# A change to a kernel

A Trainium2 kernel in Tile for eight cores. Each change is traced through the code before it is run; then its result is given, and at the end why.

## The inputs

From the reference program:

~~~python
kernel_name = 'mk_cond_seq_d2_seqx_r2_f1f0e5'
~~~

The reference program's inputs, by name, type and shape, before any split over the cores:

~~~text
x: bfloat16 [4, 1024, 576]
cond_1152: bfloat16 [4, 576]
L0_cond_W_qkv: bfloat16 [576, 1728]
L0_cond_b_qkv: bfloat16 [1728]
L0_cond_W_proj: bfloat16 [576, 576]
L0_cond_b_proj: bfloat16 [576]
L0_cond_W_fc1: bfloat16 [576, 2304]
L0_cond_b_fc1: bfloat16 [2304]
L0_cond_W_fc2: bfloat16 [2304, 576]
L0_cond_b_fc2: bfloat16 [576]
L0_cond_W_ada: bfloat16 [576, 3456]
L0_cond_b_ada: bfloat16 [3456]
L1_cond_P: bfloat16 [576, 64]
L1_cond_W: bfloat16 [2016, 576]
L1_cond_b: bfloat16 [2016]
~~~

## The kernel

This version passes the check below.

~~~python
import numpy as np
import concourse.bass as bass
import concourse.tile as tile
from concourse import mybir
from concourse.kernels.custom_comms.operand import DstId, remote_transfer
from concourse.libnrt import (
    TRN2_NUM_CORES_PER_NODE as NODE,
    PhysicalAddress,
    get_dma_mask_from_physical,
    logical_to_physical_core_id,
)
BF = mybir.dt.bfloat16
F32 = mybir.dt.float32
I32 = mybir.dt.int32
ACT = mybir.ActivationFunctionType
ALU = mybir.AluOpType
AX = mybir.AxisListType
C = 576
H = 16
D = 36
FF = 2304
T = 512
NT = 4
KT = 5
GROUPS = [list(range(8))]
KS = [(k * 128, min(128, C - k * 128)) for k in range(KT)]
def partner_table(node_id_4):
    phys_of = [logical_to_physical_core_id(lg, node_id_4, trn_type="TRN2") for lg in range(NODE)]
    t = {}
    for lg, ps in enumerate(phys_of):
        r = lg % 8
        pd = phys_of[lg - r + (r ^ 1)]
        t[ps] = (pd, get_dma_mask_from_physical(ps, pd))
    return t
PARTNER = [partner_table(0), partner_table(1)]
ALIKE = PARTNER[0] == PARTNER[1]
def partner_of(arm):
    return PARTNER[arm.node_id_4 & 1][arm.pa.phys]
def input_shard_spec():
    return {"x": (("core_a", "core_b"), "hbm", None)}
def kernel(tc, ins, outs):
    nc = tc.nc
    out = outs[0]
    x = ins["x"]
    cond = ins["cond_1152"]
    Wqkv, bqkv = ins["L0_cond_W_qkv"], ins["L0_cond_b_qkv"]
    Wproj, bproj = ins["L0_cond_W_proj"], ins["L0_cond_b_proj"]
    Wfc1, bfc1 = ins["L0_cond_W_fc1"], ins["L0_cond_b_fc1"]
    Wfc2, bfc2 = ins["L0_cond_W_fc2"], ins["L0_cond_b_fc2"]
    Wada, bada = ins["L0_cond_W_ada"], ins["L0_cond_b_ada"]
    P_in, W1, b1 = ins["L1_cond_P"], ins["L1_cond_W"], ins["L1_cond_b"]
    n = 64
    eye = np.eye(128, dtype=np.float32)
    su = np.triu(np.ones((n, n), np.float32), 1)
    consts = np.zeros((128, 128 + 64 * 2), np.float32)
    consts[:, :128] = eye
    consts[:n, 128:192] = su
    consts[:n, 192:256] = su.T
    ctab = nc.inline_tensor(consts, "ctab")
    ii = np.arange(n)
    idx = (ii * (n - 1) - ii * (ii - 1) // 2 - ii).astype(np.int32)[:, None]
    itab = nc.inline_tensor(idx, "itab")
    import contextlib
    es = contextlib.ExitStack()
    with es:
        cst = es.enter_context(tc.sbuf_pool(name="cst", bufs=1))
        wrk = es.enter_context(tc.sbuf_pool(name="wrk", bufs=2))
        psS = es.enter_context(tc.psum_pool(name="psS", bufs=2))
        psO = es.enter_context(tc.psum_pool(name="psO", bufs=2))
        psM = es.enter_context(tc.psum_pool(name="psM", bufs=2))
        def mm(o, l, r, start, stop, **kw):
            nc.tensor.matmul(o, l, r, start=start, stop=stop, **kw)
        pid = nc.sync.partition_id()
        ada = cst.tile([64, 8, 7], F32, name="ada")
        Araw = cst.tile([126, 8, 2], F32, name="Araw")
        QK = cst.tile([128, 2, 8, T], BF, name="QK", tag="big")
        KP = cst.tile([128, 8, T], BF, name="KP")
        QT, KO = QK[:, 0], QK[:, 1]
        VP = cst.tile([128, NT, H, 37], BF, name="VP")
        es_cc = es.enter_context(contextlib.ExitStack())
        cc = es_cc.enter_context(tc.collective(replica_groups=GROUPS, shared_outs=[ada[:], Araw[:], KP[:], VP[:]], sems=8))
        next_sem = iter(cc.sems)
        zeros = {}
        def zt(name, groups):
            t_ = cst.tile([128, groups, 64], F32, name=name)
            nc.gpsimd.memset(t_[:], 0.0)
            return t_
        warm = cst.tile([1, 1], F32, name="warm")
        nc.vector.memset(warm[:], 0.0)
        apid = nc.scalar.partition_id()
        c_sb = cst.tile([4, C], BF, name="c_sb")
        nc.sync.dma_start(out=c_sb[:], in_=cond[:, :])
        x_sb = cst.tile([128, NT, C], BF, name="x_sb")
        xr = x[:, :, :].flatten().rearrange("(t p c) -> p t c", p=128, c=C)
        cf = cst.tile([128, 256], F32, name="cf")
        nc.sync.dma_start(out=cf[:], in_=ctab[:, :])
        for t in range(0, NT, 2):
            nc.sync.dma_start(out=x_sb[:, t:t + 2, :], in_=xr[:, t:t + 2, :])
        Wa = cst.tile([128, KT, 448], BF, name="Wa")
        aoff = nc.s_assert_within(apid * 448 - (apid // 7) * 128, 0, 3008,
                                  skip_runtime_bounds_check_because="the index is in 0..7, so the start is 448 * index or, for index 7, 3008")
        nc.scalar.dma_start(out=Wa[:, 0:4, :], in_=Wada[0:512, bass.ds(aoff, 448)].rearrange("(k p) c -> p k c", p=128))
        nc.scalar.dma_start(out=Wa[0:64, 4, :], in_=Wada[512:576, bass.ds(aoff, 448)])
        nc.scalar.dma_start(out=Wa[64:65, 4, :], in_=bada[:].rearrange("(o c) -> o c", o=1)[:, bass.ds(aoff, 448)])
        P_sb = cst.tile([128, KT, 64], BF, name="P_sb")
        nc.sync.dma_start(out=P_sb[:, 0:4, :], in_=P_in[0:512, :].rearrange("(k p) c -> p k c", p=128))
        nc.sync.dma_start(out=P_sb[0:64, 4, :], in_=P_in[512:576, :])
        def load_w(name, W, b, cols, eng):
            w = cst.tile([128, KT, cols], BF, name=name, tag=name)
            eng.dma_start(out=w[:, 0:4, :], in_=W[0:512, :].rearrange("(k p) c -> p k c", p=128))
            eng.dma_start(out=w[0:64, 4, :], in_=W[512:576, :])
            eng.dma_start(out=w[64:65, 4, :], in_=b[:].rearrange("(o c) -> o c", o=1))
            return w
        Wq = load_w("Wq", Wqkv, bqkv, 3 * C, nc.sync)
        Wv = cst.tile([126, 2, C], BF, name="Wv")
        nc.sync.dma_start(out=Wv[:], in_=W1[bass.ds(pid * 252, 252), :].rearrange("(m p) c -> p m c", p=126))
        WvT = cst.tile([128, KT, 252], BF, name="WvT")
        nc.sync.dma_start(out=WvT[64:65, 4, :], in_=b1[:].rearrange("(o c) -> o c", o=1)[:, bass.ds(pid * 252, 252)])
        idx_sb = cst.tile([64, 1], I32, name="idx_sb")
        nc.sync.dma_start(out=idx_sb[:], in_=itab[:, :])
        Wp = load_w("Wp", Wproj, bproj, C, nc.sync)
        W1s = load_w("W1s", Wfc1, bfc1, FF, nc.sync)
        W2s = cst.tile([128, 18, C], BF, name="W2s")
        nc.sync.dma_start(out=W2s[:], in_=Wfc2[:, :].rearrange("(k p) c -> p k c", p=128))
        b2b = cst.tile([128, C], BF, name="b2b")
        nc.sync.dma_start(out=b2b[:], in_=bfc2[:].partition_broadcast(128))
        idb = cst.tile([128, 128], BF, name="idb")
        nc.vector.tensor_copy(idb[:], cf[:, 0:128])
        idf = cf[0:64, 0:64]
        MU = cf[0:64, 128:192]
        ML = cf[0:64, 192:256]
        nc.scalar.activation(warm[:], warm[:], ACT.Exp)
        psT = psM.tile([128, KT, 4], BF, name="psT", tag="M")
        for k, (k0, kn) in enumerate(KS):
            nc.tensor.transpose(psT[0:kn, k, :], c_sb[:, k0:k0 + kn], idb[0:4, 0:4])
        cT = cst.tile([128, KT, 4], F32, name="cT")
        eT = cst.tile([128, KT, 4], F32, name="eT")
        nc.vector.memset(cT[:, 4, :], 0.0)
        nc.vector.tensor_copy(cT[:, 0:4, :], psT[:, 0:4, :])
        nc.vector.tensor_copy(cT[0:64, 4, :], psT[0:64, 4, :])
        nc.scalar.activation(eT[:], cT[:], ACT.Exp, scale=-1.0)
        nc.vector.tensor_scalar(eT[:], eT[:], 1.0, None, op0=ALU.add)
        nc.vector.reciprocal(eT[:], eT[:])
        sT = cst.tile([128, KT, 4, 2], BF, name="sT")
        for d in range(2):
            nc.vector.tensor_tensor(sT[:, :, :, d], eT[:], cT[:], op=ALU.mult)
        nc.vector.memset(sT[64:65, 4, :, :], 1.0)
        psA = psM.tile([64, 7, 8], F32, name="psA", tag="M")
        for m in range(7):
            for k in range(KT):
                kn = 128 if k < 4 else 65
                mm(psA[:, m, :], Wa[0:kn, k, m * 64:(m + 1) * 64], sT[0:kn, k].rearrange("p a b -> p (a b)"), k == 0, k == KT - 1)
        ada_src = cst.tile([64, 8, 7], F32, name="ada_src")
        nc.vector.tensor_copy(ada_src[:].rearrange("p s m -> p m s"), psA[:])
        rv = next(next_sem)
        inc = cc.remote_dma_broadcast_einops(ada[:], ada_src[:], remote_sem=rv, rearrange="R p S m -> S p R m")
        cc.wait_inc(rv, inc, acquire=[ada[:]])
        adaf = ada[:].rearrange("p r m -> p (r m)")
        mod = cst.tile([128, 6, KT], F32, name="mod")
        for s in range(6):
            for par in range(2):
                nb = 5 - par
                b0 = 9 * s + par
                dst = mod[64 * par:64 * par + 64, s, 0:nb]
                cols = [b if b < 49 else b + 2 for b in range(b0, b0 + 2 * nb, 2)]
                runs = []
                for i, cidx in enumerate(cols):
                    if runs and cidx == runs[-1][1][-1] + 2:
                        runs[-1][1].append(cidx)
                    else:
                        runs.append((i, [cidx]))
                for i0, rr in runs:
                    addc = 1.0 if s in (1, 4) else 0.0
                    nc.vector.tensor_scalar(mod[64 * par:64 * par + 64, s, i0:i0 + len(rr)],
                                            adaf[:, rr[0]:rr[-1] + 1:2], addc, None, op0=ALU.add)
        mhalf = cst.tile([128, 4], F32, name="mhalf")
        nc.gpsimd.memset(mhalf[:], -0.5)
        def norm(srcs, dsts):
            m = len(srcs)
            mv = wrk.tile([128, 4, 2], F32, name="mv")
            for i, src in enumerate(srcs):
                st = wrk.tile([128, 2, 6], F32, name="st", bufs=4)
                for q in range(2):
                    nc.vector.bn_stats(st[:, q, :], src[:, q * 288:(q + 1) * 288])
                nc.vector.bn_aggr(mv[:, i, :], st[:])
            rs = wrk.tile([128, 4], F32, name="rs")
            ve = wrk.tile([128, 4], F32, name="ve")
            nc.vector.tensor_scalar(ve[:, 0:m], mv[:, 0:m, 1], 1e-6, None, op0=ALU.add)
            nc.gpsimd.tensor_tensor(rs[:, 0:m], ve[:, 0:m], mhalf[:, 0:m], op=ALU.pow)
            for i, (src, dst) in enumerate(zip(srcs, dsts)):
                nc.vector.tensor_scalar(dst, src, mv[:, i, 0:1], rs[:, i:i + 1], op0=ALU.subtract, op1=ALU.mult)
        def to_feat(src, dst, sec, tiles, k, use_act):
            k0, kn = KS[k]
            lo, n = tiles[0] * 128, len(tiles) * 128
            ps = psM.tile([128, n], BF, name="psF", tag="M")
            for i, t in enumerate(tiles):
                nc.tensor.transpose(ps[0:kn, i * 128:(i + 1) * 128], src[:, t, k0:k0 + kn], idb[:])
            d = dst[0:kn, k, lo:lo + n]
            if sec is None:
                if use_act:
                    nc.scalar.copy(d, ps[0:kn, :])
                else:
                    nc.vector.tensor_copy(d, ps[0:kn, :])
            elif use_act:
                nc.scalar.activation(d, ps[0:kn, :], ACT.Identity, bias=mod[0:kn, sec, k:k + 1], scale=mod[0:kn, sec + 1, k:k + 1])
            else:
                nc.vector.tensor_scalar(d, ps[0:kn, :], mod[0:kn, sec + 1, k:k + 1], mod[0:kn, sec, k:k + 1], op0=ALU.mult, op1=ALU.add)
        xn = cst.tile([128, NT, C], BF, name="xn", tag="xn")
        for hf in range(2):
            ts = (2 * hf, 2 * hf + 1)
            norm([x_sb[:, t, :] for t in ts], [xn[:, t, :] for t in ts])
        kp = [128, 128, 128, 128, 65]
        sh = {}
        def small(rows=64, cols=64, name="sm", bufs=3):
            return wrk.tile([rows, cols], F32, name=name, bufs=bufs)
        def zt2(name, groups):
            return [zt(name + str(i), groups) for i in range(2)]
        G = zt("G", 2)
        Wcs = zt2("Wc", 3)
        t1 = zt("t1", 1)
        Fl, Fu, Yt = zt("Fl", 2), zt("Fu", 1), zt("Yt", 2)
        P1t = zt("P1t", 2)
        Lts, Ubs = zt2("Lt", 2), zt2("Ub", 2)
        An, Exs, X2s = zt("An", 2), zt2("Ex", 1), zt2("X2", 3)
        def sq(pool_tag, name, groups=1):
            return psM.tile([128, groups, 64], F32, name=name, tag="M")
        def qr_gen():
            psg = psM.tile([64, 64], F32, name="psg", tag="M")
            for k, (k0, kn) in enumerate(KS):
                mm(psg[:], P_sb[0:kn, k, :], P_sb[0:kn, k, :], k == 0, k == KT - 1)
            nc.vector.tensor_copy(G[0:64, 0, :], psg[:])
            dscr = small(name="dscr")
            dia = cst.tile([64, 1], F32, name="dia")
            nc.vector.tensor_tensor(dscr[:], G[0:64, 0, :], idf, op=ALU.mult)
            nc.vector.reduce_sum(dia[:], dscr[:], axis=AX.X)
            nc.vector.tensor_scalar(dia[:], dia[:], 1e-30, None, op0=ALU.max)
            nc.gpsimd.tensor_tensor(dia[:], dia[:], mhalf[0:64, 0:1], op=ALU.pow)
            cur = 0
            for j in range(2):
                nc.vector.tensor_scalar(Wcs[0][0:64, j, :], idf, dia[:, 0:1], None, op0=ALU.mult)
            MLh = cst.tile([64, 64], F32, name="MLh")
            MUh = cst.tile([64, 64], F32, name="MUh")
            idh = cst.tile([64, 64], F32, name="idh")
            nc.vector.tensor_scalar(idh[:], idf, 0.5, None, op0=ALU.mult)
            nc.vector.tensor_tensor(MLh[:], ML, idh[:], op=ALU.add)
            nc.vector.tensor_tensor(MUh[:], MU, idh[:], op=ALU.add)
            yield
            for it in range(5):
                Wc = Wcs[cur]
                ps1 = sq("M", "ps1")
                mm(ps1[:], G[:], Wc[:, 1, :], True, True)
                nc.vector.tensor_copy(t1[0:64, 0, :], ps1[0:64, 0, :])
                yield
                ps2 = sq("M", "ps2")
                mm(ps2[:], Wc[:, 1:3, :], t1[:, 0, :], True, True)
                E = small(name="E")
                nc.vector.tensor_tensor(E[:], ps2[0:64, 0, :], idf, op=ALU.subtract)
                nc.vector.tensor_tensor(Fl[0:64, 0, :], E[:], MLh[:], op=ALU.mult)
                nc.vector.tensor_tensor(Fu[0:64, 0, :], E[:], MUh[:], op=ALU.mult)
                Yp = small(name="Yp")
                nc.vector.tensor_tensor(Yp[:], idf, Fu[0:64, 0, :], op=ALU.subtract)
                yield
                ps3 = sq("M", "ps3")
                mm(ps3[:], Fl[:], Fu[:, 0, :], True, True)
                nc.vector.tensor_tensor(Yt[0:64, 0, :], Yp[:], ps3[0:64, 0, :], op=ALU.add)
                yield
                ps4 = sq("M", "ps4", 2)
                mm(ps4[:, 0, :], Yt[:], Wc[:, 0, :], True, True)
                mm(ps4[:, 1, :], Wc[:, 0:2, :], Yt[:, 0, :], True, True)
                cur ^= 1
                nc.vector.tensor_copy(Wcs[cur][0:64, 0:2, :], ps4[0:64])
                yield
            Wc = Wcs[cur]
            sh["newton"] = True
            P1f = cst.tile([64, 64], F32, name="P1f")
            nc.vector.tensor_copy(P1f[:], P_sb[0:64, 0, :])
            pst = psM.tile([64, 64], F32, name="pst", tag="M")
            nc.tensor.transpose(pst[:], P1f[:], idf)
            nc.vector.tensor_copy(P1t[0:64, 0, :], pst[:])
            yield
            psq = sq("M", "psq", 2)
            mm(psq[:, 0, :], P1t[:], Wc[:, 1, :], True, True)
            mm(psq[:, 1, :], Wc[:, 1:3, :], P1t[:, 0, :], True, True)
            Qq = cst.tile([64, 2, 64], F32, name="Qq")
            nc.vector.tensor_copy(Qq[:], psq[0:64])
            yield
            rec_u = None
            NSW = 10
            for it in range(NSW):
                Lt, Ub = Lts[it % 2], Ubs[it % 2]
                Ln_, Un = Lts[(it + 1) % 2], Ubs[(it + 1) % 2]
                if it == 0:
                    Rz = Qq
                else:
                    Rz = wrk.tile([64, 2, 64], F32, name="Rz")
                    psc = sq("M", "psc", 2)
                    mm(psc[:, 0, :], Lt[:], Ub[:, 0, :], True, True)
                    mm(psc[:, 1, :], Ub[:], Lt[:, 0, :], True, True)
                    nc.vector.tensor_tensor(Rz[:], Qq[:], psc[0:64], op=ALU.subtract)
                yield
                ds = small(name="ds")
                dq = wrk.tile([64, 1], F32, name="dq")
                nc.vector.tensor_tensor(ds[:], Rz[:, 0, :], idf, op=ALU.mult)
                nc.vector.reduce_sum(dq[:], ds[:], axis=AX.X)
                sg = wrk.tile([64, 1], F32, name="sg", bufs=4)
                nc.vector.tensor_scalar(sg[:], dq[:], 0.0, 0.5, op0=ALU.is_ge, op1=ALU.subtract)
                ud = wrk.tile([64, 1], F32, name="ud", bufs=4)
                nc.vector.tensor_scalar(ud[:], sg[:], 2.0, dq[:, 0:1], op0=ALU.mult, op1=ALU.add)
                if it < NSW - 1:
                    tu = small(name="tu")
                    nc.vector.tensor_tensor(tu[:], Rz[:, 0, :], MU, op=ALU.mult)
                    nc.vector.scalar_tensor_tensor(Un[0:64, 0, :], idf, ud[:, 0:1], tu[:], op0=ALU.mult, op1=ALU.add)
                    rec_n = wrk.tile([64, 1], F32, name="rec_u", bufs=3)
                    nc.vector.reciprocal(rec_n[:], ud[:])
                    if rec_u is None:
                        rec_u = rec_n
                    tl = small(name="tl")
                    nc.vector.tensor_tensor(tl[:], Rz[:, 1, :], MU, op=ALU.mult)
                    if it == 0:
                        nc.vector.tensor_scalar(Ln_[0:64, 0, :], tl[:], rec_u[:, 0:1], None, op0=ALU.mult)
                    else:
                        nc.vector.scalar_tensor_tensor(Ln_[0:64, 0, :], tl[:], rec_u[:, 0:1], Lt[0:64, 0, :], op0=ALU.mult, op1=ALU.add)
                    rec_u = rec_n
                    yield
            sgn = cst.tile([64, 1], F32, name="sgn")
            nc.vector.tensor_scalar(sgn[:], sg[:], -2.0, None, op0=ALU.mult)
            Ws = cst.tile([64, 64], F32, name="Ws")
            nc.vector.tensor_scalar(Ws[:], Wc[0:64, 0, :], sgn[:, 0:1], None, op0=ALU.mult)
            psw = psM.tile([64, 64], F32, name="psw", tag="M")
            nc.tensor.transpose(psw[:], Ws[:], idf)
            WsT = cst.tile([64, 64], BF, name="WsT")
            nc.vector.tensor_copy(WsT[:], psw[:])
            yield
            PT = cst.tile([64, C], BF, name="PT")
            ps = psM.tile([64, C], BF, name="psP", tag="M")
            for k, (k0, kn) in enumerate(KS):
                nc.tensor.transpose(ps[:, k0:k0 + kn], P_sb[0:kn, k, :], idb[0:kn, 0:kn])
            nc.vector.tensor_copy(PT[:], ps[:])
            yield
            U = cst.tile([128, KT, 64], BF, name="U")
            ps = psM.tile([128, KT, 64], F32, name="psU", tag="M")
            for k, (k0, kn) in enumerate(KS):
                mm(ps[0:kn, k, :], PT[:, k0:k0 + kn], WsT[:], True, True)
            nc.vector.tensor_copy(U[:, 0:4, :], ps[:, 0:4, :])
            nc.vector.tensor_copy(U[0:64, 4, :], ps[0:64, 4, :])
            sh["U"] = U
            yield
            UT = cst.tile([64, C], BF, name="UT")
            for h in range(2):
                ps = psM.tile([64, 288], F32, name="psUT", tag="M")
                mm(ps[:], WsT[:], PT[:, 288 * h:288 * h + 288], True, True)
                nc.vector.tensor_copy(UT[:, 288 * h:288 * h + 288], ps[:])
                yield
            sh["UT"] = UT
            yield
        def rot_gen():
            for k, (k0, kn) in enumerate(KS):
                ps = psM.tile([128, 252], BF, name="psW", tag="M")
                for m in range(2):
                    nc.tensor.transpose(ps[0:kn, m * 126:m * 126 + 126], Wv[:, m, k0:k0 + kn], idb[0:126, 0:126])
                nc.vector.tensor_copy(WvT[0:kn, k], ps[0:kn])
                yield
            psv = psM.tile([126, 2, 8], F32, name="psv", tag="M")
            for m in range(2):
                for k in range(KT):
                    mm(psv[:, m, :], WvT[0:kp[k], k, m * 126:m * 126 + 126], sT[0:kp[k], k].rearrange("p a b -> p (a b)"), k == 0, k == KT - 1)
            v_src = cst.tile([126, 8, 2], F32, name="v_src")
            nc.vector.tensor_copy(v_src[:].rearrange("p s m -> p m s"), psv[:])
            inc = cc.remote_dma_broadcast_einops(Araw[:], v_src[:], remote_sem=sem_v, rearrange="R p S m -> S p R m")
            cc.wait_inc(sem_v, inc, acquire=[Araw[:]])
            yield
            yield
            yield
            psvt = psM.tile([16, 126], F32, name="psvt", tag="M")
            nc.tensor.transpose(psvt[:], Araw[:].rearrange("p r m -> p (r m)"), cf[0:126, 0:126])
            vt = cst.tile([16, 126], F32, name="vt")
            nc.vector.tensor_copy(vt[:], psvt[:])
            vd = nc.dram_tensor("vd", [2016], F32)
            nc.sync.dma_start(out=vd[:].rearrange("(a b) -> a b", b=126), in_=vt[:])
            Aup = cst.tile([64, 64], F32, name="Aup")
            nc.vector.memset(Aup[:, 0:1], 0.0)
            nc.gpsimd.indirect_dma_start(out=Aup[:, 1:64], out_offset=None, in_=vd[:].rearrange("(n o) -> n o", o=1),
                                         in_offset=bass.IndirectOffsetOnAxis(ap=idx_sb[:, 0:1], axis=0))
            nc.vector.tensor_tensor(Aup[:], Aup[:], MU, op=ALU.mult)
            for _ in range(6):
                yield
            psa = psM.tile([64, 64], F32, name="psa", tag="M")
            nc.tensor.transpose(psa[:], Aup[:], idf)
            SQ = 6
            DEG = 8
            Ad = small(name="Ad")
            nc.vector.tensor_tensor(Ad[:], psa[:], Aup[:], op=ALU.subtract)
            nc.vector.tensor_scalar(An[0:64, 0, :], Ad[:], 2.0 ** -SQ, None, op0=ALU.mult)
            nc.vector.scalar_tensor_tensor(Exs[0][0:64, 0, :], An[0:64, 0, :], -1.0 / DEG, idf, op0=ALU.mult, op1=ALU.add)
            cur = 0
            yield
            for d in range(DEG - 1, 0, -1):
                ps = sq("M", "pse")
                mm(ps[:], An[:], Exs[cur][:, 0, :], True, True)
                cur ^= 1
                nc.vector.scalar_tensor_tensor(Exs[cur][0:64, 0, :], ps[0:64, 0, :], 1.0 / d, idf, op0=ALU.mult, op1=ALU.add)
                yield
            E = Exs[cur]
            ps = psM.tile([64, 64], F32, name="pset", tag="M")
            nc.tensor.transpose(ps[:], E[0:64, 0, :], idf)
            nc.vector.tensor_copy(X2s[0][0:64, 0, :], E[0:64, 0, :])
            nc.vector.tensor_copy(X2s[0][0:64, 1, :], ps[:])
            yield
            for s in range(SQ):
                X2, Xn = X2s[s % 2], X2s[(s + 1) % 2]
                ps = sq("M", "psx", 2)
                mm(ps[:, 0, :], X2[:, 1:3, :], X2[:, 0, :], True, True)
                mm(ps[:, 1, :], X2[:, 0:2, :], X2[:, 1, :], True, True)
                nc.vector.tensor_copy(Xn[0:64, 0:2, :], ps[0:64])
                yield
            X2 = X2s[SQ % 2]
            while "UT" not in sh:
                yield
            RmT = cst.tile([64, 64], BF, name="RmT")
            nc.vector.tensor_tensor(RmT[:], X2[0:64, 1, :], idf, op=ALU.subtract)
            Mr = cst.tile([64, C], BF, name="Mr")
            for h in range(2):
                ps = psM.tile([64, 288], F32, name="psMr", tag="M")
                mm(ps[:], RmT[:], sh["UT"][:, 288 * h:288 * h + 288], True, True)
                nc.vector.tensor_copy(Mr[:, 288 * h:288 * h + 288], ps[:])
                yield
            sh["Mr"] = Mr
        def gate_gen():
            gb = cst.tile([128, 2, C], BF, name="gb")
            ones = cst.tile([128, 128], BF, name="ones")
            nc.vector.memset(ones[:], 1.0)
            for gi, sec in enumerate((2, 5)):
                for k, (k0, kn) in enumerate(KS):
                    dg = wrk.tile([128, 128], BF, name="dg")
                    nc.vector.tensor_scalar(dg[0:kn, 0:kn], idb[0:kn, 0:kn], mod[0:kn, sec, k:k + 1], None, op0=ALU.mult)
                    ps = psM.tile([128, 128], F32, name="psG", tag="M")
                    mm(ps[:, 0:kn], ones[0:kn, :], dg[0:kn, 0:kn], True, True)
                    nc.vector.tensor_copy(gb[:, gi, k0:k0 + kn], ps[:, 0:kn])
                    yield
            for k in range(KT):
                nc.gpsimd.tensor_tensor(Wp[0:kp[k], k, :], Wp[0:kp[k], k, :], gb[0:kp[k], 0, :], op=ALU.mult)
            for k in range(18):
                nc.gpsimd.tensor_tensor(W2s[:, k, :], W2s[:, k, :], gb[:, 1, :], op=ALU.mult)
                yield
            nc.gpsimd.tensor_tensor(b2b[:], b2b[:], gb[:, 1, :], op=ALU.mult)
            yield
        hT = cst.tile([128, KT, T], BF, name="hT", tag="hT")
        VO = cst.tile([128, NT, H, 37], BF, name="VO")
        O_sb = cst.tile([128, NT, C], BF, name="O_sb")
        OT = cst.tile([128, KT, T], BF, name="OT")
        x1b = cst.tile([128, NT, C], F32, name="x1b")
        xn2 = xn
        nc.gpsimd.memset(VO[:, :, :, 36:37], 1.0)
        nc.gpsimd.memset(hT[64:65, 4, :], 1.0)
        nc.gpsimd.memset(OT[64:65, 4, :], 1.0)
        sem_v = next(next_sem)
        g_qr, g_rot, g_gate = qr_gen(), rot_gen(), gate_gen()
        while "newton" not in sh:
            next(g_qr)
        for k in range(KT):
            to_feat(xn, hT, 0, range(NT), k, k % 2 == 1)
        def qk(p, which):
            dst, base = ((QT, 0), (KO, C))[which]
            ps = psM.tile([128, T], F32, name="psQ", tag="M")
            for k in range(KT):
                for h in range(2):
                    c0 = base + (2 * p + h) * D
                    mm(ps[64 * h:64 * h + 64, :], Wq[0:kp[k], k, c0:c0 + 64], hT[0:kp[k], k, :], k == 0, k == KT - 1)
            nc.vector.tensor_copy(dst[:, p, :], ps[:])
        def vproj(t):
            for h in range(2):
                ps = psM.tile([128, 288], F32, name="psV", tag="M")
                for k in range(KT):
                    mm(ps[:], hT[0:kp[k], k, t * 128:(t + 1) * 128], Wq[0:kp[k], k, 2 * C + 288 * h:2 * C + 288 * h + 288],
                       k == 0, k == KT - 1)
                nc.vector.tensor_copy(VO[:, t, 8 * h:8 * h + 8, 0:36], ps[:].rearrange("p (a d) -> p a d", d=D))
        def exchange(pairs):
            rv = next(next_sem)
            for arm in tc.SwitchCoreId([mybir.EngineType.Pool], n=NODE if ALIKE else 4 * NODE):
                dst, mask = partner_of(arm)
                pa = PhysicalAddress.from_phys(dst)
                engines = [e for e in range(16) if mask >> e & 1]
                share = len(engines) // len(pairs)
                sends = []
                for n_, (d, s) in enumerate(pairs):
                    m = sum(1 << e for e in engines[n_ * share:(n_ + 1) * share])
                    sends.append(remote_transfer(dst_ids=[DstId(rid=pa.rid, pnc=pa.pnc)], dma_engine_mask=m,
                                                 remote_sem=rv.sem, src=s, dst=d))
                cc.remote_dma_fused(sends)
            cc.wait_inc(rv, share * len(pairs), acquire=[d for d, _ in pairs])
        oacc = {}
        def unit(p, hf, own, kt2):
            if (p, hf) not in oacc:
                oacc[p, hf] = psO.tile([128, 2, 2, 37], F32, name="psOa", tag="O")
            oa = oacc[p, hf]
            Ks, Vs = (KO, VO) if own else (KP, VP)
            S = psS.tile([128, 2, 2, 256], F32, name="psS", tag="S")
            for j in range(2):
                kt = 2 * kt2 + j
                for h in range(2):
                    mm(S[:, h, j, :], Ks[64 * h:64 * h + D, p, kt * 128:(kt + 1) * 128], QT[64 * h:64 * h + D, p, hf * 256:hf * 256 + 256],
                       j == 0, True, skip_group_check=True)
            Pt = wrk.tile([128, 2, 2, 256], BF, name="Pt", bufs=4)
            nc.scalar.activation(Pt[:], S[:], ACT.Exp, scale=float(D) ** -0.5)
            for j in range(2):
                for h in range(2):
                    for q in range(2):
                        first = own and kt2 == 0 and j == 0 and h == 0 and q == 0
                        last = (not own) and kt2 == 1 and j == 1 and h == 1 and q == 1
                        mm(oa[:, q, h, :], Pt[:, h, j, q * 128:(q + 1) * 128], Vs[:, 2 * kt2 + j, 2 * p + h, :], first, last, skip_group_check=True)
            if not own and kt2 == 1:
                rec = wrk.tile([128, 2, 2, 1], F32, name="rec")
                nc.vector.reciprocal(rec[:], oa[:, :, :, 36:37])
                nc.vector.tensor_tensor(O_sb[:, 2 * hf:2 * hf + 2, 72 * p:72 * p + 72].rearrange("p q (h d) -> p q h d", h=2), oa[:, :, :, 0:36],
                                        rec[:].broadcast_to([128, 2, 2, 36]), op=ALU.mult)
        def post(hf, act):
            ts = (2 * hf, 2 * hf + 1)
            for k in range(KT):
                to_feat(O_sb, OT, None, ts, k, act and k % 2 == 1)
                yield
            x1s = []
            for t in ts:
                x1 = wrk.tile([128, C], F32, name="x1", bufs=3)
                for h in range(2):
                    ps = psM.tile([128, 288], F32, name="psPr", tag="M")
                    for k in range(KT):
                        mm(ps[:], OT[0:kp[k], k, t * 128:(t + 1) * 128], Wp[0:kp[k], k, 288 * h:288 * h + 288], k == 0, k == KT - 1)
                    nc.vector.tensor_tensor(x1[:, 288 * h:288 * h + 288], ps[:], x_sb[:, t, 288 * h:288 * h + 288], op=ALU.add)
                    yield
                x1s.append(x1)
            norm([x1[:] for x1 in x1s], [xn2[:, t, :] for t in ts])
            for t, x1 in zip(ts, x1s):
                nc.gpsimd.tensor_tensor(x1b[:, t, :], x1[:], b2b[:], op=ALU.add)
            yield
            for k in range(KT):
                to_feat(xn2, h2T, 3, ts, k, act and k % 2 == 1)
                yield
        def step(g, n=1):
            for _ in range(n):
                next(g, None)
        def drain(g):
            for _ in g:
                pass
        def vo_flat(v):
            return v[:].rearrange("p t h d -> p (t h d)")
        def kx(a, b):
            return KP[:, a:b, :].rearrange("p a t -> p (a t)"), KO[:, a:b, :].rearrange("p a t -> p (a t)")
        qk(0, 0)
        qk(0, 1)
        for kt2 in range(2):
            vproj(2 * kt2)
            vproj(2 * kt2 + 1)
            unit(0, 0, True, kt2)
        exchange([kx(0, 1), (vo_flat(VP), vo_flat(VO))])
        qk(1, 0)
        qk(1, 1)
        exchange([kx(1, 2)])
        todo = [(p, w) for p in range(2, 8) for w in range(2)]
        units = []
        units += [(1, 0, True, 0), (1, 0, True, 1)]
        units += [(0, 0, False, 0), (0, 0, False, 1), (1, 0, False, 0), (1, 0, False, 1)]
        for p in range(2, 8):
            units += [(p, 0, o, j) for o in (True, False) for j in range(2)]
        done = 2
        for i, u in enumerate(units):
            unit(*u)
            if todo and u[0] < 8:
                p, w = todo.pop(0)
                qk(p, w)
                if w == 1 and p in (3, 5, 7):
                    exchange([kx(p - 1, p + 1)])
            else:
                step(g_qr)
            step(g_rot)
            step(g_gate)
        h2T = cst.tile([128, KT, T], BF, name="h2T", tag="hT")
        nc.gpsimd.memset(h2T[64:65, 4, :], 1.0)
        g_post = post(0, False)
        n = 0
        for p in range(8):
            for o in (True, False):
                for j in range(2):
                    unit(p, 1, o, j)
                    step(g_qr)
                    step(g_rot)
                    step(g_gate)
                    n += 1
                    if n > 3:
                        step(g_post)
        for g in (g_qr, g_rot, g_gate, g_post):
            drain(g)
        es_cc.close()
        U, Mr = sh["U"], sh["Mr"]
        gT = cst.tile([128, 18, T], BF, name="gT", tag="big")
        evs = [cst.tile([128, 2, 8, C], BF, name="ev0", tag="Wq"), cst.tile([128, 2, 8, C], BF, name="ev1", tag="W1s")]
        cc = es.enter_context(tc.collective(replica_groups=GROUPS, shared_outs=[e[:] for e in evs], sems=4))
        next_sem = iter(cc.sems)
        def fc1(hf, g):
            for m0 in range(0, 18, 4):
                nm = min(4, 18 - m0)
                ps = psS.tile([128, 4, 256], F32, name="psF1", tag="S")
                for j in range(nm):
                    m = m0 + j
                    for k in range(KT):
                        mm(ps[:, j, :], W1s[0:kp[k], k, m * 128:(m + 1) * 128], h2T[0:kp[k], k, hf * 256:hf * 256 + 256], k == 0 and j % 2 == 0, k == KT - 1,
                           skip_group_check=True)
                    step(g)
                nc.scalar.activation(gT[:, m0:m0 + nm, hf * 256:hf * 256 + 256], ps[:, 0:nm, :], ACT.Gelu_apprx_tanh)
        def fc2(t):
            ps = psS.tile([128, 2, 512], F32, name="psF2", tag="S")
            for h in range(2):
                for k in range(18):
                    mm(ps[:, h, 0:288], gT[:, k, t * 128:(t + 1) * 128], W2s[:, k, 288 * h:288 * h + 288], k == 0, k == 17)
            return ps
        def finish(t, ps):
            x2 = wrk.tile([128, C], F32, name="x2")
            nc.vector.tensor_tensor(x2[:].rearrange("p (h c) -> p h c", h=2), ps[:, :, 0:288],
                                    x1b[:, t, :].rearrange("p (h c) -> p h c", h=2), op=ALU.add)
            x2h = wrk.tile([128, C], BF, name="x2h")
            nc.vector.tensor_copy(x2h[:], x2[:])
            yield
            pst2 = psM.tile([128, KT, 128], BF, name="pst2", tag="M")
            for k, (k0, kn) in enumerate(KS):
                nc.tensor.transpose(pst2[0:kn, k, :], x2h[:, k0:k0 + kn], idb[:])
            x2T = wrk.tile([128, KT, 128], BF, name="x2T")
            nc.vector.tensor_copy(x2T[:, 0:4, :], pst2[:, 0:4, :])
            nc.scalar.copy(x2T[0:64, 4, :], pst2[0:64, 4, :])
            yield
            psz = psO.tile([64, 128], F32, name="psz", tag="O")
            for k, (k0, kn) in enumerate(KS):
                mm(psz[:], U[0:kn, k, :], x2T[0:kn, k, :], k == 0, k == KT - 1)
            zT = wrk.tile([64, 128], BF, name="zT")
            nc.vector.tensor_copy(zT[:], psz[:])
            yield
            psr = [psM.tile([128, 288], F32, name="psR", tag="M") for _ in range(2)]
            for h in range(2):
                mm(psr[h][:], zT[:], Mr[:, 288 * h:288 * h + 288], True, True)
            fin = wrk.tile([128, C], BF, name="fin")
            for h in range(2):
                nc.vector.tensor_tensor(fin[:, 288 * h:288 * h + 288], psr[h][:], x2[:, 288 * h:288 * h + 288], op=ALU.add)
            every = evs[t // 2][:, t % 2]
            rv = next(next_sem)
            inc = cc.remote_dma_broadcast_einops(every, fin[:], remote_sem=rv, repeat="R p c -> S p R c")
            cc.wait_inc(rv, inc, acquire=[every])
            ov = out[:, :, :].flatten().rearrange("(r t p c) -> t p r c", r=8, t=NT, p=128)
            nc.sync.dma_start(out=ov[t], in_=every)
        g1 = post(1, True)
        fc1(0, g1)
        drain(g1)
        a0 = fc2(0)
        a1 = fc2(1)
        f0 = finish(0, a0)
        f1 = finish(1, a1)
        def both():
            for g in (f0, f1):
                for _ in g:
                    yield
                yield
        gb_ = both()
        fc1(1, gb_)
        drain(gb_)
        a2 = fc2(2)
        f2 = finish(2, a2)
        a3 = fc2(3)
        drain(f2)
        drain(finish(3, a3))
~~~

## The check

Each version is built for the chip and then run in the instruction-level simulator with its race detector on. The run must end, and the outputs must be finite and agree with the reference within bounds. A version can fail by a data race, a semaphore race, a deadlock, NaN or inf, wrong values, a read of memory that it has not written, or a refusal by the build. The simulator fills memory that was never written with NaN and refuses most reads of bytes that still belong to an earlier tile. Tile gives a tile its slot at its first write; tiles of one tag take their slots in the order in which the code first writes them, while other ready work may be reordered; a deadlock over slots is found when the kernel is built.

## Change 1, to the kernel above

~~~diff
--- before.py
+++ after.py
@@ -66,7 +66,8 @@
         cst = es.enter_context(tc.sbuf_pool(name="cst", bufs=1))
         wrk = es.enter_context(tc.sbuf_pool(name="wrk", bufs=2))
         psS = es.enter_context(tc.psum_pool(name="psS", bufs=2))
-        psO = es.enter_context(tc.psum_pool(name="psO", bufs=2))
+        psO = es.enter_context(tc.psum_pool(name="psO", bufs=1))
+        psC = es.enter_context(tc.psum_pool(name="psC", bufs=1))
         psM = es.enter_context(tc.psum_pool(name="psM", bufs=2))
         def mm(o, l, r, start, stop, **kw):
             nc.tensor.matmul(o, l, r, start=start, stop=stop, **kw)
@@ -94,36 +95,52 @@
         xr = x[:, :, :].flatten().rearrange("(t p c) -> p t c", p=128, c=C)
         cf = cst.tile([128, 256], F32, name="cf")
         nc.sync.dma_start(out=cf[:], in_=ctab[:, :])
-        for t in range(0, NT, 2):
-            nc.sync.dma_start(out=x_sb[:, t:t + 2, :], in_=xr[:, t:t + 2, :])
         Wa = cst.tile([128, KT, 448], BF, name="Wa")
         aoff = nc.s_assert_within(apid * 448 - (apid // 7) * 128, 0, 3008,
                                   skip_runtime_bounds_check_because="the index is in 0..7, so the start is 448 * index or, for index 7, 3008")
         nc.scalar.dma_start(out=Wa[:, 0:4, :], in_=Wada[0:512, bass.ds(aoff, 448)].rearrange("(k p) c -> p k c", p=128))
         nc.scalar.dma_start(out=Wa[0:64, 4, :], in_=Wada[512:576, bass.ds(aoff, 448)])
         nc.scalar.dma_start(out=Wa[64:65, 4, :], in_=bada[:].rearrange("(o c) -> o c", o=1)[:, bass.ds(aoff, 448)])
+        for t in range(0, NT):
+            nc.sync.dma_start(out=x_sb[:, t, :], in_=xr[:, t, :])
+        def load_w(name, W, b, cols, eng, step=4):
+            w = cst.tile([128, KT, cols], BF, name=name, tag=name)
+            load_into(w, W, b, eng, step)
+            return w
+        def load_into(w, W, b, eng, step):
+            for k in range(0, 4, step):
+                eng.dma_start(out=w[:, k:k + step, :], in_=W[128 * k:128 * (k + step), :].rearrange("(k p) c -> p k c", p=128))
+            eng.dma_start(out=w[0:64, 4, :], in_=W[512:576, :])
+            eng.dma_start(out=w[64:65, 4, :], in_=b[:].rearrange("(o c) -> o c", o=1))
+        Wq = load_w("Wq", Wqkv, bqkv, 3 * C, nc.sync, 1)
         P_sb = cst.tile([128, KT, 64], BF, name="P_sb")
         nc.sync.dma_start(out=P_sb[:, 0:4, :], in_=P_in[0:512, :].rearrange("(k p) c -> p k c", p=128))
         nc.sync.dma_start(out=P_sb[0:64, 4, :], in_=P_in[512:576, :])
-        def load_w(name, W, b, cols, eng):
-            w = cst.tile([128, KT, cols], BF, name=name, tag=name)
-            eng.dma_start(out=w[:, 0:4, :], in_=W[0:512, :].rearrange("(k p) c -> p k c", p=128))
-            eng.dma_start(out=w[0:64, 4, :], in_=W[512:576, :])
-            eng.dma_start(out=w[64:65, 4, :], in_=b[:].rearrange("(o c) -> o c", o=1))
-            return w
-        Wq = load_w("Wq", Wqkv, bqkv, 3 * C, nc.sync)
         Wv = cst.tile([126, 2, C], BF, name="Wv")
         nc.sync.dma_start(out=Wv[:], in_=W1[bass.ds(pid * 252, 252), :].rearrange("(m p) c -> p m c", p=126))
         WvT = cst.tile([128, KT, 252], BF, name="WvT")
         nc.sync.dma_start(out=WvT[64:65, 4, :], in_=b1[:].rearrange("(o c) -> o c", o=1)[:, bass.ds(pid * 252, 252)])
         idx_sb = cst.tile([64, 1], I32, name="idx_sb")
         nc.sync.dma_start(out=idx_sb[:], in_=itab[:, :])
-        Wp = load_w("Wp", Wproj, bproj, C, nc.sync)
-        W1s = load_w("W1s", Wfc1, bfc1, FF, nc.sync)
+        Wp = cst.tile([128, KT, C], BF, name="Wp")
+        W1s = cst.tile([128, KT, FF], BF, name="W1s", tag="W1s")
         W2s = cst.tile([128, 18, C], BF, name="W2s")
-        nc.sync.dma_start(out=W2s[:], in_=Wfc2[:, :].rearrange("(k p) c -> p k c", p=128))
         b2b = cst.tile([128, C], BF, name="b2b")
-        nc.sync.dma_start(out=b2b[:], in_=bfc2[:].partition_broadcast(128))
+        def load_late(src):
+            nc.vector.tensor_copy(Wp[:, :, 0:1], src.broadcast_to([128, KT, 1]))
+            load_into(Wp, Wproj, bproj, nc.sync, 4)
+        def load_late1(src, lo, hi):
+            nc.vector.tensor_copy(W1s[:, lo:hi, 0:1], src.broadcast_to([128, hi - lo, 1]))
+            for k in range(lo, min(hi, 4)):
+                nc.sync.dma_start(out=W1s[:, k, :], in_=Wfc1[128 * k:128 * (k + 1), :])
+            if hi == 5:
+                nc.sync.dma_start(out=W1s[0:64, 4, :], in_=Wfc1[512:576, :])
+                nc.sync.dma_start(out=W1s[64:65, 4, :], in_=bfc1[:].rearrange("(o c) -> o c", o=1))
+        def load_late2(src, lo, hi):
+            nc.vector.tensor_copy(W2s[:, lo:hi, 0:1], src.broadcast_to([128, hi - lo, 1]))
+            nc.sync.dma_start(out=W2s[:, lo:hi, :], in_=Wfc2[128 * lo:128 * hi, :].rearrange("(k p) c -> p k c", p=128))
+            if lo == 0:
+                nc.sync.dma_start(out=b2b[:], in_=bfc2[:].partition_broadcast(128))
         idb = cst.tile([128, 128], BF, name="idb")
         nc.vector.tensor_copy(idb[:], cf[:, 0:128])
         idf = cf[0:64, 0:64]
@@ -145,13 +162,15 @@
         for d in range(2):
             nc.vector.tensor_tensor(sT[:, :, :, d], eT[:], cT[:], op=ALU.mult)
         nc.vector.memset(sT[64:65, 4, :, :], 1.0)
-        psA = psM.tile([64, 7, 8], F32, name="psA", tag="M")
-        for m in range(7):
+        psA = psM.tile([128, 4, 8], F32, name="psA", tag="M")
+        for m in range(4):
+            w = min(128, 448 - 128 * m)
             for k in range(KT):
                 kn = 128 if k < 4 else 65
-                mm(psA[:, m, :], Wa[0:kn, k, m * 64:(m + 1) * 64], sT[0:kn, k].rearrange("p a b -> p (a b)"), k == 0, k == KT - 1)
+                mm(psA[0:w, m, :], Wa[0:kn, k, m * 128:m * 128 + w], sT[0:kn, k].rearrange("p a b -> p (a b)"), k == 0, k == KT - 1)
         ada_src = cst.tile([64, 8, 7], F32, name="ada_src")
-        nc.vector.tensor_copy(ada_src[:].rearrange("p s m -> p m s"), psA[:])
+        for par in range(2):
+            nc.vector.tensor_copy(ada_src[:, :, par:7:2].rearrange("p s m -> p m s"), psA[64 * par:64 * par + 64, 0:4 - par, :])
         rv = next(next_sem)
         inc = cc.remote_dma_broadcast_einops(ada[:], ada_src[:], remote_sem=rv, rearrange="R p S m -> S p R m")
         cc.wait_inc(rv, inc, acquire=[ada[:]])
@@ -223,9 +242,9 @@
         Lts, Ubs = zt2("Lt", 2), zt2("Ub", 2)
         An, Exs, X2s = zt("An", 2), zt2("Ex", 1), zt2("X2", 3)
         def sq(pool_tag, name, groups=1):
-            return psM.tile([128, groups, 64], F32, name=name, tag="M")
+            return psC.tile([128, groups, 64], F32, name=name, tag="C")
         def qr_gen():
-            psg = psM.tile([64, 64], F32, name="psg", tag="M")
+            psg = psC.tile([64, 64], F32, name="psg", tag="C")
             for k, (k0, kn) in enumerate(KS):
                 mm(psg[:], P_sb[0:kn, k, :], P_sb[0:kn, k, :], k == 0, k == KT - 1)
             nc.vector.tensor_copy(G[0:64, 0, :], psg[:])
@@ -274,7 +293,7 @@
             sh["newton"] = True
             P1f = cst.tile([64, 64], F32, name="P1f")
             nc.vector.tensor_copy(P1f[:], P_sb[0:64, 0, :])
-            pst = psM.tile([64, 64], F32, name="pst", tag="M")
+            pst = psC.tile([64, 64], F32, name="pst", tag="C")
             nc.tensor.transpose(pst[:], P1f[:], idf)
             nc.vector.tensor_copy(P1t[0:64, 0, :], pst[:])
             yield
@@ -326,19 +345,19 @@
             nc.vector.tensor_scalar(sgn[:], sg[:], -2.0, None, op0=ALU.mult)
             Ws = cst.tile([64, 64], F32, name="Ws")
             nc.vector.tensor_scalar(Ws[:], Wc[0:64, 0, :], sgn[:, 0:1], None, op0=ALU.mult)
-            psw = psM.tile([64, 64], F32, name="psw", tag="M")
+            psw = psC.tile([64, 64], F32, name="psw", tag="C")
             nc.tensor.transpose(psw[:], Ws[:], idf)
             WsT = cst.tile([64, 64], BF, name="WsT")
             nc.vector.tensor_copy(WsT[:], psw[:])
             yield
             PT = cst.tile([64, C], BF, name="PT")
-            ps = psM.tile([64, C], BF, name="psP", tag="M")
+            ps = psC.tile([64, C], BF, name="psP", tag="C")
             for k, (k0, kn) in enumerate(KS):
                 nc.tensor.transpose(ps[:, k0:k0 + kn], P_sb[0:kn, k, :], idb[0:kn, 0:kn])
             nc.vector.tensor_copy(PT[:], ps[:])
             yield
             U = cst.tile([128, KT, 64], BF, name="U")
-            ps = psM.tile([128, KT, 64], F32, name="psU", tag="M")
+            ps = psC.tile([128, KT, 64], F32, name="psU", tag="C")
             for k, (k0, kn) in enumerate(KS):
                 mm(ps[0:kn, k, :], PT[:, k0:k0 + kn], WsT[:], True, True)
             nc.vector.tensor_copy(U[:, 0:4, :], ps[:, 0:4, :])
@@ -347,7 +366,7 @@
             yield
             UT = cst.tile([64, C], BF, name="UT")
             for h in range(2):
-                ps = psM.tile([64, 288], F32, name="psUT", tag="M")
+                ps = psC.tile([64, 288], F32, name="psUT", tag="C")
                 mm(ps[:], WsT[:], PT[:, 288 * h:288 * h + 288], True, True)
                 nc.vector.tensor_copy(UT[:, 288 * h:288 * h + 288], ps[:])
                 yield
@@ -355,12 +374,12 @@
             yield
         def rot_gen():
             for k, (k0, kn) in enumerate(KS):
-                ps = psM.tile([128, 252], BF, name="psW", tag="M")
+                ps = psC.tile([128, 252], BF, name="psW", tag="C")
                 for m in range(2):
                     nc.tensor.transpose(ps[0:kn, m * 126:m * 126 + 126], Wv[:, m, k0:k0 + kn], idb[0:126, 0:126])
                 nc.vector.tensor_copy(WvT[0:kn, k], ps[0:kn])
                 yield
-            psv = psM.tile([126, 2, 8], F32, name="psv", tag="M")
+            psv = psC.tile([126, 2, 8], F32, name="psv", tag="C")
             for m in range(2):
                 for k in range(KT):
                     mm(psv[:, m, :], WvT[0:kp[k], k, m * 126:m * 126 + 126], sT[0:kp[k], k].rearrange("p a b -> p (a b)"), k == 0, k == KT - 1)
@@ -371,7 +390,7 @@
             yield
             yield
             yield
-            psvt = psM.tile([16, 126], F32, name="psvt", tag="M")
+            psvt = psC.tile([16, 126], F32, name="psvt", tag="C")
             nc.tensor.transpose(psvt[:], Araw[:].rearrange("p r m -> p (r m)"), cf[0:126, 0:126])
             vt = cst.tile([16, 126], F32, name="vt")
             nc.vector.tensor_copy(vt[:], psvt[:])
@@ -384,7 +403,7 @@
             nc.vector.tensor_tensor(Aup[:], Aup[:], MU, op=ALU.mult)
             for _ in range(6):
                 yield
-            psa = psM.tile([64, 64], F32, name="psa", tag="M")
+            psa = psC.tile([64, 64], F32, name="psa", tag="C")
             nc.tensor.transpose(psa[:], Aup[:], idf)
             SQ = 6
             DEG = 8
@@ -401,7 +420,7 @@
                 nc.vector.scalar_tensor_tensor(Exs[cur][0:64, 0, :], ps[0:64, 0, :], 1.0 / d, idf, op0=ALU.mult, op1=ALU.add)
                 yield
             E = Exs[cur]
-            ps = psM.tile([64, 64], F32, name="pset", tag="M")
+            ps = psC.tile([64, 64], F32, name="pset", tag="C")
             nc.tensor.transpose(ps[:], E[0:64, 0, :], idf)
             nc.vector.tensor_copy(X2s[0][0:64, 0, :], E[0:64, 0, :])
             nc.vector.tensor_copy(X2s[0][0:64, 1, :], ps[:])
@@ -420,7 +439,7 @@
             nc.vector.tensor_tensor(RmT[:], X2[0:64, 1, :], idf, op=ALU.subtract)
             Mr = cst.tile([64, C], BF, name="Mr")
             for h in range(2):
-                ps = psM.tile([64, 288], F32, name="psMr", tag="M")
+                ps = psC.tile([64, 288], F32, name="psMr", tag="C")
                 mm(ps[:], RmT[:], sh["UT"][:, 288 * h:288 * h + 288], True, True)
                 nc.vector.tensor_copy(Mr[:, 288 * h:288 * h + 288], ps[:])
                 yield
@@ -455,18 +474,21 @@
         nc.gpsimd.memset(OT[64:65, 4, :], 1.0)
         sem_v = next(next_sem)
         g_qr, g_rot, g_gate = qr_gen(), rot_gen(), gate_gen()
-        while "newton" not in sh:
-            next(g_qr)
         for k in range(KT):
             to_feat(xn, hT, 0, range(NT), k, k % 2 == 1)
-        def qk(p, which):
-            dst, base = ((QT, 0), (KO, C))[which]
+        def qk(m):
             ps = psM.tile([128, T], F32, name="psQ", tag="M")
             for k in range(KT):
-                for h in range(2):
-                    c0 = base + (2 * p + h) * D
-                    mm(ps[64 * h:64 * h + 64, :], Wq[0:kp[k], k, c0:c0 + 64], hT[0:kp[k], k, :], k == 0, k == KT - 1)
-            nc.vector.tensor_copy(dst[:, p, :], ps[:])
+                mm(ps[:], Wq[0:kp[k], k, 128 * m:128 * m + 128], hT[0:kp[k], k, :], k == 0, k == KT - 1)
+            st = wrk.tile([128, T], BF, name="qst", bufs=3)
+            nc.vector.tensor_copy(st[:], ps[:])
+            f = 128 * m
+            while f < 128 * m + 128:
+                which, h = f // C, (f % C) // D
+                e = min(which * C + (h + 1) * D, 128 * m + 128)
+                row = 64 * (h % 2) + (f % C) - h * D
+                nc.sync.dma_start(out=QK[row:row + e - f, which, h // 2, :], in_=st[f - 128 * m:e - 128 * m, :])
+                f = e
         def vproj(t):
             for h in range(2):
                 ps = psM.tile([128, 288], F32, name="psV", tag="M")
@@ -544,35 +566,32 @@
         def vo_flat(v):
             return v[:].rearrange("p t h d -> p (t h d)")
         def kx(a, b):
-            return KP[:, a:b, :].rearrange("p a t -> p (a t)"), KO[:, a:b, :].rearrange("p a t -> p (a t)")
-        qk(0, 0)
-        qk(0, 1)
-        for kt2 in range(2):
-            vproj(2 * kt2)
-            vproj(2 * kt2 + 1)
-            unit(0, 0, True, kt2)
-        exchange([kx(0, 1), (vo_flat(VP), vo_flat(VO))])
-        qk(1, 0)
-        qk(1, 1)
-        exchange([kx(1, 2)])
-        todo = [(p, w) for p in range(2, 8) for w in range(2)]
-        units = []
-        units += [(1, 0, True, 0), (1, 0, True, 1)]
+            return [(KP[r:r + D, a:b, :].rearrange("p a t -> p (a t)"), KO[r:r + D, a:b, :].rearrange("p a t -> p (a t)")) for r in (0, 64)]
+        for m in (0, 4, 5, 1):
+            qk(m)
+        for t in range(4):
+            vproj(t)
+        exchange(kx(0, 2) + [(vo_flat(VP), vo_flat(VO))])
+        events = {1: [(qk, 6)], 2: [(qk, 2)], 3: [(exchange, kx(2, 4))], 5: [(qk, 7)], 7: [(qk, 3)], 8: [(exchange, kx(4, 6))],
+                  9: [(qk, 8)], 11: [(exchange, kx(6, 8))]}
+        events.setdefault(4, []).append((load_late, KP[:, 1:2, 0:1]))
+        events.setdefault(6, []).append((load_late1, KP[:, 1:2, 0:1], 0, 5))
+        events.setdefault(10, []).append((load_late2, KP[:, 3:4, 0:1], 0, 6))
+        events.setdefault(15, []).append((load_late2, KP[:, 5:6, 0:1], 6, 12))
+        events.setdefault(20, []).append((load_late2, KP[:, 7:8, 0:1], 12, 18))
+        units = [(0, 0, True, 0), (0, 0, True, 1), (1, 0, True, 0), (1, 0, True, 1)]
         units += [(0, 0, False, 0), (0, 0, False, 1), (1, 0, False, 0), (1, 0, False, 1)]
-        for p in range(2, 8):
+        units = [(0, 0, True, 0), (0, 0, True, 1), (0, 0, False, 0), (0, 0, False, 1)]
+        for p in range(1, 8):
             units += [(p, 0, o, j) for o in (True, False) for j in range(2)]
-        done = 2
         for i, u in enumerate(units):
             unit(*u)
-            if todo and u[0] < 8:
-                p, w = todo.pop(0)
-                qk(p, w)
-                if w == 1 and p in (3, 5, 7):
-                    exchange([kx(p - 1, p + 1)])
-            else:
-                step(g_qr)
+            for f_, *a_ in events.get(i, []):
+                f_(*a_)
+            step(g_qr)
             step(g_rot)
-            step(g_gate)
+            if i > 8:
+                step(g_gate)
         h2T = cst.tile([128, KT, T], BF, name="h2T", tag="hT")
         nc.gpsimd.memset(h2T[64:65, 4, :], 1.0)
         g_post = post(0, False)
~~~

### Trace

1. Hunks in order.
   - Pools: `psO` drops to `bufs=1`; a new `psC` has `bufs=1`.
   - Loads: `x_sb` in four DMAs after `Wa`; `Wq` per 128-row block, before `P_sb`. `Wp`, `W1s`, `W2s` and `b2b` are filled later by `load_late`, `load_late1`, `load_late2`, each starting with a vector copy from a slice of `KP`.
   - `psA` becomes `[128, 4, 8]`, evacuated by two strided copies.
   - `sq` and the generators' PSUM tiles move to tag "C".
   - The `newton` pre-run goes.
   - `qk(m)` projects 128 packed features into staging tile `qst`, and DMAs scatter them into `QK`.
   - `kx` sends rows 0:36 and 64:100 only; exchanges, units and steps are rescheduled.

2. PSUM space. `psS`: `[128, 2, 2, 256]` F32 is 4096 bytes, two banks, times two slots, so four. `psO` one, `psC` one, `psM` two. Total eight of eight banks, so it fits.

3. Can the single "O" slot lock up? `units` is reassigned to pair 0 own, own, remote, remote, then pairs 1..7 likewise. `oacc[0,0]` is first written at unit 0 and last read by `rec` and the `tensor_tensor` at unit 3; `oacc[1,0]` is first written at unit 4. The hf=1 loop has the same nesting, and `psz` is consumed before the next `psz`. Never are two needed at once. Closed.

4. Can the single "C" slot lock up? A tile would have to stay live across another's first write. In `qr_gen`, ps1 is copied to `t1` before its yield, ps2 is read by `E`, ps3 by `Yt`, ps4 by the copy into `Wcs[cur]`. In `rot_gen`, psW, psv, psvt, pse and psx are each evacuated before their yield; psa is read by `Ad` before the next. No interleaving holds two. Closed.

5. `psA`. m=0..2 write 128 rows; m=3 has w = 448-384 = 64. Column block 2m sits in rows 0:64, block 2m+1 in rows 64:128. par 0 copies `psA[0:64, 0:4]` to columns 0,2,4,6; par 1 copies `psA[64:128, 0:3]` to 1,3,5. All seven blocks land where they did. Each group finishes its five matmuls before the next start in that bank; the Trainium skill's PSUM page says a start clears bits, not data, so finished columns survive.

6. `qk` packing. m=0: f=0, h=0, e=36, row 0; f=36, h=1, row 64; f=72, h=2, pair 1, row 0; f=108, e=128, row 64, 20 rows. m=1 starts at f=128: h=3, row 64+128-108=84, 16 rows, completing 84:100. m=4: f=512, h=14, row 8, 28 rows; f=540, h=15, row 64; f=576 turns to which=1, h=0, row 0, and f=612 gives h=1, row 64, 28 rows. m=8: f=1024, f%C=448, h=12, row 16; the last piece ends at 1152. So head rows 0:36 and 64:100 are covered in each pair, while rows 36:64 and 100:128 of `QK` now have no writer. `unit` reads `64 * h:64 * h + D`, so it never touches those rows.

7. Are features ready in order? m=0,4,5,1 give q 0..255 and k 0..191: pairs 0 and 1 need k 0..143. qk(6) at unit 1 gives k to 319, and the exchange at 3 needs 144..287. qk(7) at 5 gives 447; the exchange at 8 needs to 431. qk(8) at 9 gives 575; the exchange at 11 needs all. q: qk(2) at 2 and qk(3) at 7 precede pair 3 at unit 12. Remote pair 2 starts at unit 10, after the exchange at 3. Order holds.

8. Exchange counts. `share = len(engines) // len(pairs)` and the wait is `share * len(pairs)`. With three pairs, 16 engines would give 5 and 15. The mask itself is in a helper not printed; no finding. Semaphores: `rv` for ada, `sem_v` and four exchanges make six of eight.

9. Late loads versus `gate_gen`. Gate steps start at i=9; ten gate yields end at i=18, and i=19 multiplies `Wp` and W2s k=0. k=12 falls at i=31. `load_late` ran at 4, `load_late2` at 10, 15, 20. Every weight block is written before its multiply in code order. `W1s` at 6 precedes `fc1`.

10. What does the ordering copy read? `load_late(KP[:, 1:2, 0:1])` at event 4 runs `nc.vector.tensor_copy(Wp[:, :, 0:1], src.broadcast_to([128, KT, 1]))`. The source is all 128 partitions, pair 1, column 0. Writers of `KP`: nothing memsets it in the printed code; only remote transfers write it. `kx` now builds destinations `KP[r:r + D, a:b, :]` for r in (0, 64), so partitions 0..35 and 64..99. Before, `KP[:, a:b, :]` carried all 128, filled from 64-wide windows.

11. Does anything else fill partitions 36..63 and 100..127 of `KP`? `shared_outs` and `acquire=[d ...]` only name the buffer; the tile has its own name in a one-buffer pool and no memset. `VP` goes elsewhere. The partner's sends use the same `kx`, so the same rows. The 56 partitions are therefore never written on any core, and the copy at event 4 reads them. `load_late1` at 6 repeats it on pair 1, and `load_late2` at 10, 15, 20 on pairs 3, 5, 7.

12. Does the value matter? The following DMAs overwrite column 0 for k=0..3 and for rows 0:65 of k=4; only rows 65.. of k=4 keep the fill, and `kp[4]` is 65, so outputs would not see it. Yet the read itself touches never-written bytes, which the check names as a failure.

13. Weighing. Scheduling, packing, slots and banks hold as traced. The certain event, independent of schedule, is the first late-load copy reading 56 partitions of `KP` that no transfer writes. It precedes any output. Forecast: refused as a read of unwritten memory, with NaN appearing on the way as the neighbouring way of naming it.

Verdict before the run: it reads memory that it has not written, or goes out of bounds (chance of passing: 9 in 100).

### Result

The version read memory that it had not written, or went out of bounds.

~~~text
concourse.bass_interp.WorkerFailure: Worker process crashed during simulation: 4 (exit code 1)
Worker 4 raised RuntimeError: Attempt to read data for sbuf tensor KP_117 (id: 9) accessed memory that's partially uninitialized
~~~

## Trying a fix

Steps 10 and 11 found this fault: worker 4 reports tensor `KP_117` "partially uninitialized", which fits the 128-partition `src` against transferred rows 0:36 and 64:100. All three late-load copies can read the two written blocks only; the second also keeps the bias rows of `Wp` and `W1s` ordered.

~~~diff
--- before.py
+++ after.py
@@ -128,8 +128,10 @@
         b2b = cst.tile([128, C], BF, name="b2b")
         def load_late(src):
-            nc.vector.tensor_copy(Wp[:, :, 0:1], src.broadcast_to([128, KT, 1]))
+            for r in (0, 64):
+                nc.vector.tensor_copy(Wp[r:r + D, :, 0:1], src[r:r + D, :, :].broadcast_to([D, KT, 1]))
             load_into(Wp, Wproj, bproj, nc.sync, 4)
         def load_late1(src, lo, hi):
-            nc.vector.tensor_copy(W1s[:, lo:hi, 0:1], src.broadcast_to([128, hi - lo, 1]))
+            for r in (0, 64):
+                nc.vector.tensor_copy(W1s[r:r + D, lo:hi, 0:1], src[r:r + D, :, :].broadcast_to([D, hi - lo, 1]))
             for k in range(lo, min(hi, 4)):
                 nc.sync.dma_start(out=W1s[:, k, :], in_=Wfc1[128 * k:128 * (k + 1), :])
@@ -138,5 +140,6 @@
                 nc.sync.dma_start(out=W1s[64:65, 4, :], in_=bfc1[:].rearrange("(o c) -> o c", o=1))
         def load_late2(src, lo, hi):
-            nc.vector.tensor_copy(W2s[:, lo:hi, 0:1], src.broadcast_to([128, hi - lo, 1]))
+            for r in (0, 64):
+                nc.vector.tensor_copy(W2s[r:r + D, lo:hi, 0:1], src[r:r + D, :, :].broadcast_to([D, hi - lo, 1]))
             nc.sync.dma_start(out=W2s[:, lo:hi, :], in_=Wfc2[128 * lo:128 * hi, :].rearrange("(k p) c -> p k c", p=128))
             if lo == 0:
~~~

Both copies read only rows that the acquired transfers filled, and every weight DMA, including row 64 of block 4, still overlaps a copied element and so waits for it. The DMAs overwrite every copied element that is later used. No tile or semaphore is added. The remaining risk is a fault hidden behind the crash, such as the engine share of the three-pair exchange or the later `events` order; the trace supports both, so passing is likely. Chance of passing: 84 in 100.

The patched version passed the check.

The pass confirms that the refused reads are gone in the simulator; the patched version was not run on a chip. This cures the fault: the copies span transferred rows and still hold the weight DMAs back, at the price of one further vector copy per helper call, five in all. No hunk was tested alone. The try's "the trace supports both" is false of the engine share: step 8 had "no finding" on the mask.

## Why change 1 failed

A wait through `acquire=` orders a read of the buffer after the announced count, but the transfers fill only the bytes sent. The rule comes from the check: a vector copy's read of bytes never written fails, even where nothing uses the value. Before the change nothing could meet it, since no copy read `KP` for order alone, the exchange sent all 128 partitions, and `unit` read `D` rows per head. On a chip: not run.

The trace in hindsight. The forecast was right, and steps 10 and 11 decided it.

Step 1 is too broad where it says that the generators' PSUM tiles move to tag "C": those of `qr_gen` and `rot_gen` do, but `gate_gen` keeps `psG` on tag "M". The forecast does not rest on that. Step 8 left the engine mask open because its helper is not printed.

The failing run stopped at the `KP` read, so it settles little else. The patched version keeps the packed `qk`, the exchange counts and the gate order, so its pass settles those doubts for the simulator, not for the chip. Step 13's NaN was only a side possibility; the simulator refused the read itself.

To carry over. When a change narrows which partitions a transfer fills, check every reader of that buffer, including copies that exist only to create a dependency, and compare their partition range with the range sent or otherwise written.
